# A change to a kernel

A Trainium2 kernel in raw Bass. Each change is traced through the code before it is run; then its result is given, and at the end why.

## The inputs

The reference program's inputs, by name, type and shape:

~~~text
x: float32 [12500, 256]
src: int32 [200000]
dst: int32 [200000]
edge_attr3_1x1: float32 [200000, 1, 1]
L0_gnn_W: float32 [256, 256]
L0_gnn_w_att_src: float32 [1, 4, 64]
L0_gnn_w_att_dst: float32 [1, 4, 64]
L0_ffn_router_w1: float32 [256, 128]
L0_ffn_router_b1: float32 [128]
L0_ffn_router_w2: float32 [128, 6]
L0_ffn_router_b2: float32 [6]
L0_ffn_expert_w1: float32 [6, 256, 256]
L0_ffn_expert_b1: float32 [6, 256]
L0_ffn_expert_w2: float32 [6, 256, 256]
L0_ffn_expert_b2: float32 [6, 256]
L0_ffn_expert_w3: float32 [6, 256, 256]
L0_ffn_expert_b3: float32 [6, 256]
~~~

## The kernel

This version passes the check below. Parts that the changes do not touch are left out, as marked.

~~~python
import numpy as np
import concourse.bass as bass
from concourse import mybir
from contextlib import ExitStack
F32 = mybir.dt.float32
BF16 = mybir.dt.bfloat16
I32 = mybir.dt.int32
U16 = mybir.dt.uint16
ALU = mybir.AluOpType
ACT = mybir.ActivationFunctionType
AX = mybir.AxisListType
P = 128
N, D = 12500, 256
HEADS, OUT = 4, 64
E = 200000
GT = 8
GE = GT * P
NG = -(-E // GE)
EP = NG * GE
NB = -(-N // P)
NBD = NB + 1
LASTROWS = N - (NB - 1) * P
NPAIR = NB // 2
ROW = D + HEADS
LINE = D + 2 * HEADS
NX = 6
RH = 128
RING = 4
NCH = NG // RING
CI = 6
NI = NG + NB - 1
HI = CI // 2
NSLOT = NCH * CI
NW = NSLOT + 4
SUMS_AT = 0
LOOK_AT = SUMS_AT + 4 * NW
NODE_AT = LOOK_AT + 2 * NW
READY = NODE_AT + 2 * NW
NIT = NSLOT // HI
DUE = READY + NIT + 2
REL = DUE + NIT + 1
PLAN = REL + NG
HB = 7
NQ = NB // HB
ER = 98
EW = EP // ER
PAD_DST = 99999.0
PAD_16 = 60000.0
EPS = 1e-5
SLOPE = 0.2
SPREAD = 60.0
AR = 16
WAITING = 4
TINY = 1e-37
YW = D + 8
TILE = 2 * P
NT = NBD - 1 + NX - 1
BEYOND = 65536.0
RSQRT_BITS = float(0x5f3759df)
assert NG % RING == 0 and NQ * HB == NB and NQ % 2 == 0 and NCH * CI >= NI and EW == 2 * GE and NB % 2 == 0
def not_negative(engine, into, word):
    engine.reg_alu(into, word, 0, ALU.max)
def identity(nc, ident, done, count):
    nc.gpsimd.memset(ident[:, :], 0.0).then_inc(done, 1)
    nc.gpsimd.wait_ge(done, count + 1)
    nc.gpsimd.affine_select(out=ident[:, :], in_=ident[:, :], compare_op=ALU.not_equal, fill=1.0,
                            base=0, pattern=[[-1, P]], channel_multiplier=1).then_inc(done, 1)
class Steps:
    def __init__(self, engine, sem, base=0):
        self.engine, self.sem, self.base, self.n = engine, sem, base, 0
    def did(self, instruction):
        instruction.then_inc(self.sem, 1)
        self.n += 1
    def settle(self):
        self.engine.wait_ge(self.sem, self.base + self.n)
def layer_norm_steps(nc, st, raw, stats, mv, rs, normed, n, ln_asked, ln_given, nth, free=None):
    dve = nc.vector
    v, r, t = rs
    for i in range(n):
        st.did(dve.bn_stats(stats[:, i, :], raw[:, i, :]))
    st.settle()
    st.did(dve.memset(t[:, 0:n], 0.0))
    for i in range(n):
        st.did(dve.bn_aggr(mv[:, i, :], stats[:, i, :]))
    st.settle()
    dve.tensor_scalar(v[:, 0:n], mv[:, 0:n, 1], EPS, None, ALU.add).then_inc(ln_asked, 1)
    dve.wait_ge(ln_given, nth)
    st.did(dve.tensor_tensor(t[:, 0:n], r[:, 0:n], r[:, 0:n], ALU.mult))
    st.settle()
    st.did(dve.tensor_tensor(t[:, 0:n], t[:, 0:n], v[:, 0:n], ALU.mult))
    st.settle()
    st.did(dve.tensor_scalar(t[:, 0:n], t[:, 0:n], -0.5, 1.5, ALU.mult, ALU.add))
    st.settle()
    st.did(dve.tensor_tensor(t[:, 0:n], t[:, 0:n], r[:, 0:n], ALU.mult))
    if free is not None:
        dve.wait_ge(*free)
    st.settle()
    for i in range(n):
        st.did(dve.tensor_scalar(normed[:, i, :], raw[:, i, :], mv[:, i, 0:1], t[:, i:i + 1],
                                 ALU.subtract, ALU.mult))
def rsqrt_guess(nc, n, v, r, asked, given, between, nth):
    act = nc.scalar
    act.wait_ge(asked, nth)
    act.activation(r[:, 0:n], v[:, 0:n], ACT.Ln).then_inc(between, 1)
    act.wait_ge(between, nth)
    act.activation(r[:, 0:n], r[:, 0:n], ACT.Exp, scale=-0.5).then_inc(given, 1)
def sort_edges(nc, K, edges, sorted_edges):
    NT = EP // P
    with ExitStack() as ctx:
        sb = lambda n, s, d=F32: ctx.enter_context(nc.sbuf_tensor("so_" + n, s, d))
        rows, wide = sb("rows", [ER, 3, EW]), sb("wide", [ER, EW, 4])
# ... lines 112 to 139 left out
        def _(pool):
            unsorted = pool.value_load(K.unsorted[0:1, 0:1], min_val=0, max_val=1)
            with pool.If(unsorted > 0):
# ... lines 143 to 147 left out
                with pool.Fori(0, NT) as t:
                    pool.wait_ge(to_place, t + 1)
                    pool.sem_inc(made, 1)
                    nc.gpsimd.indirect_dma_start(sorted_edges, bass.IndirectOffsetOnAxis(ap=at_i[:, 0:1], axis=0),
# ... lines 152 to 212 left out
def exact_bounds(nc, K, table, sched):
    BIG = 3e38
    with ExitStack() as ctx:
        sb = lambda n, s, d=F32: ctx.enter_context(nc.sbuf_tensor("xb_" + n, s, d))
        rows, drow, idx = sb("rows", [P, GT, LINE]), sb("drow", [P, GE]), sb("idx", [P, GT], I32)
        off, masked = sb("off", [P, GE]), sb("masked", [P, HEADS * P])
        top, most = sb("top", [P, HEADS, GT]), sb("most", [P, HEADS])
        node_max, up = sb("node_max", [P, NBD, HEADS]), sb("up", [P, NBD, HEADS])
        ps = ctx.enter_context(nc.psum_tensor("xb_ps", [P, 512], F32))
        names = ("row_in", "idx_in", "idx_seen", "gathered", "steps", "spread", "masked_", "done")
        row_in, idx_in, idx_seen, gathered, steps, spread, maxed, done = [
# ... lines 224 to 229 left out
        def _(sp):
            far = sp.value_load(K.far_apart[0:1, 0:1], min_val=0, max_val=1)
            reg = sp.alloc_register("xb_sp_g")
            with sp.If(far > 0):
                sp.sem_inc(done, 1)
                with sp.Fori(0, NI) as k:
                    g = word(sp, reg, k, 0, NG - 1)
# ... lines 237 to 241 left out
        def _(pool):
            far = pool.value_load(K.far_apart[0:1, 0:1], min_val=0, max_val=1)
            reg = pool.alloc_register("xb_pool_g")
            with pool.If(far > 0):
                with pool.Fori(0, NI) as k:
                    g = word(pool, reg, k, 0, NG - 1)
                    pool.wait_ge(done, k + 1)
                    pool.sem_inc(idx_seen, 1)
                    nc.gpsimd.tensor_copy(idx[:, :], K.src_col[:, bass.ds(g, 1), :].rearrange("p a j -> p (a j)"))\
# ... lines 251 to 253 left out
                    for j in range(GT):
                        nc.gpsimd.indirect_dma_start(rows[:, j, :], None, table,
                                                     bass.IndirectOffsetOnAxis(ap=idx[:, j:j + 1], axis=0),
                                                     bounds_check=N - 1).then_inc(gathered, 16)
        @block.tensor
        def _(pe):
            far = pe.value_load(K.far_apart[0:1, 0:1], min_val=0, max_val=1)
            with pe.If(far > 0):
                with pe.Fori(0, NI) as k:
                    pe.wait_ge(gathered, 16 * GT * (k + 1))
                    for j in range(GT):
                        if j:
                            pe.wait_ge(maxed, k * GT + j)
# ... lines 267 to 271 left out
        def _(dve):
# ... lines 273 to 275 left out
            with dve.If(far > 0):
# ... lines 277 to 279 left out
                PER = 4 + 2 * GT
                with dve.Fori(0, NI) as k:
# ... lines 282 to 288 left out
                    for j in range(GT):
                        dve.wait_ge(spread, k * GT + j + 1)
# ... lines 291 to 309 left out
def edge_tables(nc, edges, K, sched):
    with ExitStack() as ctx:
# ... lines 312 to 322 left out
        item_cmp, group_cmp, pair_cmp = sb("icmp", [P, 320]), sb("gcmp", [P, NG]), sb("pcmp", [NPAIR, 2 * NCH])
# ... lines 324 to 326 left out
        rel = sb("rel", [1, NG])
        pairs = sb("pairs", [1, 2 * NCH])
# ... lines 329 to 361 left out
        def _(pe):
# ... lines 363 to 384 left out
            nc.tensor.matmul(psB[0:1, 0:NG], ones[0:NB, :], group_cmp[0:NB, :],
# ... lines 386 to 390 left out
            nc.tensor.matmul(psB[0:1, 0:2 * NCH], ones[0:NPAIR, :], pair_cmp[:, :],
                             start=True, stop=True).then_inc(summed, 1)
        @block.vector
        def _(dve):
# ... lines 395 to 409 left out
            for n in range(12):
                a, j0 = n // 4, 4 * (n % 4)
                dve.wait_ge(turned, n + 1)
                out = (K.src_col, K.dst_col, K.dist_col)[a]
                to = out.rearrange("p (q s) j -> p s j q", s=2)[:, j0 // GT, j0 % GT:j0 % GT + 4, :]
# ... lines 415 to 430 left out
            st.did(v.tensor_scalar(group_cmp[0:NB, :], kk[0:NB, 0:NG], first[0:NB, 0:1], None, ALU.is_ge))
# ... lines 432 to 438 left out
            st.did(v.tensor_scalar(flat_g[:, :], flat_g[:, :], 0.0, float(NG - 1), ALU.max, ALU.min))
# ... lines 440 to 445 left out
            st.did(v.scalar_tensor_tensor(rel[:, :], kk[0:1, 0:NG], 1.0, psB[0:1, 0:NG], ALU.add, ALU.add))
# ... lines 447 to 450 left out
            st.did(v.tensor_scalar(pair_cmp[:, :], kk[0:NPAIR, 0:2 * NCH], float(HI), float(HI - 1), ALU.mult, ALU.add))
# ... lines 452 to 456 left out
            st.did(v.tensor_copy(pairs[:, :], psB[0:1, 0:2 * NCH]))
# ... lines 458 to 469 left out
            st.did(v.tensor_copy(tab[:, READY + 1:READY + 2 * NCH], pairs[:, 0:2 * NCH - 1]))
            st.did(v.tensor_scalar(tab[:, DUE + 1:DUE + NIT], pairs[:, 0:NIT - 1], -float(WAITING), 0.0, ALU.add, ALU.max))
            st.did(v.tensor_copy(tab[:, REL + RING:REL + NG], rel[:, 0:NG - RING]))
# ... lines 473 to 476 left out
def lookup_table(nc, K):
    with ExitStack() as ctx:
# ... lines 479 to 484 left out
        steps, asked, turned = [ctx.enter_context(nc.semaphore("lt_" + n)) for n in ("steps", "asked", "turned")]
# ... lines 486 to 525 left out
def constants(nc, K, W, att_src, att_dst):
    with ExitStack() as ctx:
# ... lines 528 to 533 left out
        loaded, made, steps = [ctx.enter_context(nc.semaphore("c_" + n)) for n in names]
# ... lines 535 to 728 left out
                    nc.scalar.activation(K.scores[:, bass.ds(i, 1), :].rearrange("p a b -> p (a b)"),
                                         psF[k][:, D + HEADS:D + 3 * HEADS], ACT.Copy).then_inc(scored, 1)
            rsqrt = lambda q: rsqrt_guess(nc, HB, rs[0], rs[1], asked, given, between, q + 1)
            rsqrt(0)
            make_rows(0, 0, None)
            make_rows(1, 1, None)
            with act.Fori(1, LAST) as it:
                make_rows(2 * it, 0, it)
                make_rows(2 * it + 1, 1, it)
            make_rows(2 * LAST, 0, LAST)
            make_rows(2 * LAST + 1, 1, LAST, more=False)
        @block.tensor
        def _(pe):
            def multiply(q, h, first=0):
                def turn(u):
                    k = (h * HB + u) % 2
                    for c in range(2):
                        t = nc.tensor.transpose(psT[k][:, c * P:(c + 1) * P], xn[h][:, u, c * P:(c + 1) * P],
                                                K.ident[:, :])
                    t.then_inc(turned, 1)
                pe.wait_ge(normed, q + 1)
                turn(0)
                for u in range(HB):
                    i = q * HB + u
                    k = (h * HB + u) % 2
                    if u + 1 < HB:
                        turn(u + 1)
                    pe.wait_ge(copied, i + 1)
                    if u >= 2 or not first:
                        pe.wait_ge(row_made, i - 1)
                        pe.wait_ge(scored, i - 1)
                    for c in range(2):
                        m = nc.tensor.matmul(psF[k][:, 0:D + 3 * HEADS], xT[k][:, c * P:(c + 1) * P], K.wcat[:, c, :],
                                             start=(c == 0), stop=(c == 1))
                    m.then_inc(multiplied, 1)
            multiply(0, 0, first=1)
            multiply(1, 1)
            with pe.Fori(1, LAST) as it:
                multiply(2 * it, 0)
                multiply(2 * it + 1, 1)
            pe.wait_ge(e_compared, 1)
            nc.tensor.matmul(psN[0:1, 0:2], ones[:, :], some[:, :], start=True, stop=True).then_inc(e_counted, 1)
            multiply(2 * LAST, 0)
            multiply(2 * LAST + 1, 1)
def main_stage(nc, K, table, x, sched, ydram, w, out):
    rw1, rb1, rw2, rb2 = w[0:4]
    with ExitStack() as ctx:
        def sb(n, s, d=F32):
            return ctx.enter_context(nc.sbuf_tensor("m_" + n, s, d))
        def sem(n):
            return ctx.enter_context(nc.semaphore("m_" + n))
        rows = sb("rows", [P, RING, GT, LINE])
        drow = sb("drow", [P, RING, GE], U16)
        by_edge = [sb(f"by_edge{i}", [P, GT, P]) for i in range(3)]
        by_node = [sb(f"by_node{i}", [P, GE], BF16) for i in range(3)]
        apart = [sb(f"apart{i}", [P, GE], BF16) for i in range(3)]
        one = sb("one", [P, 1])
        z = [sb(f"z{i}", [P, GT, HEADS]) for i in range(3)]
        e_sum = [sb(f"e_sum{i}", [P, GT, 8]) for i in range(3)]
        e_both = [sb(f"e_both{i}", [P, GT, 8]) for i in range(3)]
        msg = [sb(f"msg{i}", [P, GT, ROW]) for i in range(3)]
        sums = sb("sums", [P, AR, ROW])
        r1, rb = sb("r1", [P, 2, RH]), sb("rb", [P, 1])
        r2 = sb("r2", [P, NX])
        none = sb("none", [P, 2])
        xb, x1 = [sb(n, [P, 2, D]) for n in ("xb", "x1")]
        y = sb("y", [P, 2, YW])
        den, stats, mv = sb("den", [P, 2, HEADS]), sb("stats", [P, 2, 6]), sb("mv", [P, 2, 2])
        var, inv, newton = [sb(n, [P, 2]) for n in ("var", "inv", "newton")]
        yT = sb("yT", [P, 2, 2 * P])
        rhT = sb("rhT", [P, 2 * P])
        plan = sb("plan", [1, PLAN], I32)
        less_base = sb("less_base", [P, NBD])
        look_parts = sb("look_parts", [P, NBD, 24], BF16)
        look_full = sb("look_full", [P, NBD, 8])
        look_rest = sb("look_rest", [P, NBD, 8])
        bank = lambda n: ctx.enter_context(nc.psum_tensor("m_" + n, [P, 512], F32))
        psA = [bank(f"A{i}") for i in range(3)]
        psE = [bank(f"E{i}") for i in range(3)]
        psT, psR = bank("T"), bank("R")
        ps_logits = psR[:, 320:336].rearrange("p (i n) -> p i n", n=8)
        wd = [a[:, 320:320 + GT * HEADS].rearrange("p (j h) -> p j h", h=HEADS) for a in psA]
        in_block = [a[:, 384:384 + GT] for a in psA]
        gathered = [sem(f"gathered{i}") for i in range(RING)]
        spread_row = [sem(f"spread_row{i}") for i in range(RING)]
        gathers_seen = sem("gathers_seen")
        group_ready, edge_onehots, looked_up = sem("group_ready"), sem("edge_onehots"), sem("looked_up")
        scored, exped, weighted = sem("scored"), sem("exped"), sem("weighted")
        summed, added = sem("summed"), sem("added")
        parts_added, both_added, relative = sem("parts_added"), sem("both_added"), sem("relative")
        z_kept, wd_made, slot_free = sem("z_kept"), sem("wd_made"), sem("slot_free")
        asked, given, between = sem("asked"), sem("given"), sem("between")
        plan_in, look_steps = sem("plan_in"), sem("look_steps")
        light_steps, apart_made, node_onehots = sem("light_steps"), sem("apart_made"), sem("node_onehots")
        weights_in, ready = sem("weights_in"), sem("ready")
        x_in, y_made, y_turned, y_copied = sem("x_in"), sem("y_made"), sem("y_turned"), sem("y_copied")
        rh_made, rh_copied, logits, lg_copied = sem("rh_made"), sem("rh_copied"), sem("logits"), sem("lg_copied")
        x1_stored, y_stored = sem("x1_stored"), sem("y_stored")
        block = ctx.enter_context(nc.Block("main"))
        @block.sync
        def _(sp):
            sp.dma_start(plan[:, :], sched).then_inc(plan_in, 16)
            def spread(at, i):
                sp.dma_start(drow[:, i, :], K.dst_row[bass.ds(at, GE)].partition_broadcast(P))\
                  .then_inc(spread_row[i], 16)
            def announce(c, i):
                sp.wait_ge(gathered[i], 16 * GT * (c + 1))
                sp.sem_inc(gathers_seen, 1)
                sp.wait_ge(spread_row[i], 16 * (c + 1))
                sp.sem_inc(group_ready, 1)
            for i in range(RING):
                spread(i * GE, i)
            sp.dma_start(r1[:, :, :], rw1.rearrange("(c p) n -> p c n", p=P)).then_inc(weights_in, 16)
            sp.dma_start(r2[:, :], rw2).then_inc(weights_in, 16)
            sp.dma_start(rb[:, :], rb1.rearrange("(p a) -> p a", a=1)).then_inc(weights_in, 16)
            for i in range(RING - 1):
                announce(0, i)
            sp.wait_ge(plan_in, 16)
            regs = [sp.alloc_register(f"sp_rel{i}") for i in range(RING)]
            until = [sp.alloc_register(f"sp_until{i}") for i in range(RING)]
            with sp.Fori(1, NCH) as c:
                sp.load(regs, plan[0:1, bass.ds(c * RING + REL, RING)])
                for r, word in zip(until, regs):
                    not_negative(sp, r, word)
                rel = [sp.snap(r, min_val=1, max_val=NI + 1) for r in until]
                for i in range(RING):
                    at = sp.snap((c * RING + i) * GE)
                    sp.wait_ge(weighted, rel[i])
                    sp.sem_inc(slot_free, 1)
                    spread(at, i)
                    if i:
                        announce(c, i - 1)
                    else:
                        announce(c - 1, RING - 1)
# ... lines 863 to 868 stand in the diff
                        rows[:, g % RING, j, :], None, table,
                        bass.IndirectOffsetOnAxis(ap=K.src_col[:, g, j:j + 1], axis=0)).then_inc(gathered[g % RING], 16)
            for g in range(NG):
# ... lines 872 to 878 stand in the diff
        @block.vector
        def _(dve):
            v = nc.vector
            HALF = GT // 2
            CASES = ((0, slice(0, GT)), (1, slice(HALF, GT)), (2, slice(0, HALF)))
            flat = lambda t: t.rearrange("p a n -> p (a n)")
            words = [[dve.alloc_register(f"dve_word{q}{i}") for i in range(4)] for q in range(3)]
            groups = [dve.alloc_register(f"dve_group{q}") for q in range(3)]
            done, ready_pairs, due_pairs, due_word = [dve.alloc_register("dve_" + n) for n in ("done", "ready", "due", "due_word")]
            def fetch(q, k):
                dve.load(words[q], plan[0:1, bass.ds(k * 4 + SUMS_AT, 4)])
                not_negative(dve, groups[q], words[q][1])
            def rows_of(q):
                group = dve.snap(groups[q], min_val=0, max_val=NG - 1)
                return group, rows[:, bass.ds(group % RING, 1), :, :].rearrange("p a j n -> p (a j) n")
            def number_in_block(q):
                block = dve.snap(words[q][2], min_val=0, max_val=NB)
                group = dve.snap(groups[q], min_val=0, max_val=NG - 1)
                v.tensor_scalar(in_block[q], K.dst_col[:, bass.ds(group, 1), :].rearrange("p a j -> p (a j)"),
                                less_base[:, bass.ds(block, 1)], None, ALU.add).then_inc(relative, 1)
            def edge_onehot(k, q):
                half = dve.snap(words[q][3], min_val=0, max_val=2)
                for case, tiles in CASES:
                    with dve.If(half == case):
                        n = tiles.stop - tiles.start
                        dve.wait_ge(relative, k + 1)
                        v.tensor_tensor(by_edge[q][:, tiles, :], in_block[q][:, tiles].unsqueeze(2).broadcast_to([P, n, P]),
                                        K.row[:, :].unsqueeze(1).broadcast_to([P, n, P]), ALU.is_equal)\
                         .then_inc(edge_onehots, 1)
            def add_parts(k, q):
                dve.wait_ge(looked_up, k + 1)
                v.tensor_reduce(e_sum[q][:, :, :], psE[q][:, 0:GT * 24].rearrange("p (j n c) -> p j c n", n=3, c=8),
                                AX.X, ALU.add).then_inc(parts_added, 1)
            def add_score(k, q):
                group, rws = rows_of(q)
                dve.wait_ge(group_ready, group + 1)
                dve.wait_ge(parts_added, k + 1)
                v.tensor_tensor(e_both[q][:, :, :], e_sum[q][:, :, :], rws[:, :, D:LINE], ALU.add).then_inc(both_added, 1)
            def larger_score(k, q):
                dve.wait_ge(both_added, k + 1)
                v.tensor_tensor(z[q][:, :, :], e_both[q][:, :, 0:HEADS], e_both[q][:, :, HEADS:8], ALU.max)\
                 .then_inc(scored, 1)
            def item(k, i):
                after = (i + 1) % 3
                add_parts(k + 1, after)
                add_score(k + 1, after)
                group, rws = rows_of(i)
                dve.wait_ge(exped, k + 1)
                v.tensor_tensor(wd[i], msg[i][:, :, D:ROW], flat(K.dist_col[:, bass.ds(group, 1), :])
                                .unsqueeze(2).broadcast_to([P, GT, HEADS]), ALU.mult).then_inc(wd_made, 1)
                larger_score(k + 1, after)
                half = dve.snap(words[i][3], min_val=0, max_val=2)
                for case, tiles in CASES:
                    with dve.If(half == case):
                        dve.wait_ge(wd_made, k + 1)
                        v.tensor_tensor(
                            msg[i][:, tiles, 0:D].rearrange("p j (h n) -> p j h n", h=HEADS),
                            rws[:, tiles, 0:D].rearrange("p j (h n) -> p j h n", h=HEADS),
                            wd[i][:, tiles, :].unsqueeze(3).broadcast_to([P, tiles.stop - tiles.start, HEADS, OUT]),
                            ALU.mult).then_inc(weighted, 1)
                before = dve.snap(words[i][0], min_val=0, max_val=NB)
                fetch((i + 2) % 3, k + 2)
                number_in_block(after)
                add_sums(k, before, after)
                edge_onehot(k + 1, after)
            def add_sums(k, before, q):
                dve.wait_ge(summed, k + 2)
                dve.wait_ge(added, k + 1)
                to = flat(sums[:, bass.ds(before % AR, 1), :])
                v.tensor_tensor(to, to, psA[q][:, 0:ROW], ALU.add).then_inc(added, 1)
            A_STEPS, L_STEPS = 11, 16
            def take_sums(pair, adds):
                st = Steps(dve, light_steps, pair * L_STEPS)
                both = sums[:, bass.ds((pair % (AR // 2)) * 2, 2), :]
                dve.wait_ge(added, adds)
                st.did(v.tensor_scalar(den[:, :, :], both[:, :, D:ROW], TINY, None, ALU.max))
                st.settle()
                st.did(v.reciprocal(den[:, :, :], den[:, :, :]))
                dve.wait_ge(x1_stored, 16 * (pair + 1))
                st.settle()
                for i in range(2):
                    st.did(v.tensor_tensor(
                        x1[:, i, :].rearrange("p (h n) -> p h n", h=HEADS),
# ... lines 962 to 1054 left out
        def _(act):
# ... lines 1056 to 1068 left out
            def onehot(k, i, early=False):
                g = act.snap(groups[i], min_val=0, max_val=NG - 1)
# ... lines 1071 to 1076 left out
                a.activation(apart[i][:, :], drow[:, bass.ds(g % RING, 1), :].rearrange("p a n -> p (a n)"), ACT.Abs,
# ... lines 1078 to 1180 left out
        def _(pe):
# ... lines 1182 to 1186 left out
            def look_up(k, i, b):
                pe.wait_ge(node_onehots, k + 1)
                for j in range(GT):
# ... lines 1190 to 1193 left out
            def sum_up(k, i, half):
                for case, tiles in ((0, range(GT)), (1, range(GT // 2, GT)), (2, range(GT // 2))):
# ... lines 1196 to 1285 left out
def experts(nc, K, ydram, w, out):
# ... lines 1287 to 1290 left out
    with ExitStack() as ctx:
        def sb(n, s, d=F32):
            return ctx.enter_context(nc.sbuf_tensor("x_" + n, s, d))
        def sem(n):
            return ctx.enter_context(nc.semaphore("x_" + n))
# ... lines 1296 to 1300 left out
        sel, before = sb("sel", [P, NB, NX], BF16), sb("before", [P, NB, NX], BF16)
# ... lines 1302 to 1314 left out
        YR, CR = 8, 3
# ... lines 1316 to 1322 left out
        loaded, made, steps, bias_in = sem("loaded"), sem("made"), sem("steps"), sem("bias_in")
        exp_asked, exp_given = sem("exp_asked"), sem("exp_given")
        sel_made, cnt_made, cntb_made, before_made, ranked = [
            sem(n) for n in ("sel_made", "cnt_made", "cntb_made", "before_made", "ranked")]
        gates_made, gates_stored = sem("gates_made"), sem("gates_stored")
        low_ready, low_by_pool, low_by_act, low_by_dve, low_apart, high_made, mapped, slots_made = [
            sem(n) for n in ("low_ready", "low_by_pool", "low_by_act", "low_by_dve", "low_apart", "high_made", "mapped",
                             "slots_made")]
        gathered = [sem(f"gathered{i}") for i in range(YR)]
        scattered, turned, y_copied = sem("scattered"), sem("turned"), sem("y_copied")
        l1_done, l2_done, l3_done = sem("l1_done"), sem("l2_done"), sem("l3_done")
        h1_made, h2_made, biased, weighed, con_made = [sem(n) for n in ("h1_made", "h2_made", "biased", "weighed", "con_made")]
        c1_made, c2_made, c3_made = sem("c1_made"), sem("c2_made"), sem("c3_made")
# ... lines 1336 to 1357 left out
        def _(pool):
# ... lines 1359 to 1371 left out
            def gather(t):
                for i in range(2):
                    g.indirect_dma_start(yr[t % YR][:, i, :], None, ydram,
                                         bass.IndirectOffsetOnAxis(ap=from_i[:, 2 * t + i:2 * t + i + 1], axis=0))\
                     .then_inc(gathered[t % YR], 16)
            def scatter(t):
# ... lines 1378 to 1380 left out
                for i in range(2):
                    g.indirect_dma_start(out, bass.IndirectOffsetOnAxis(ap=to_i[:, 2 * t + i:2 * t + i + 1], axis=0),
# ... lines 1383 to 1603 left out
        def _(pe):
# ... lines 1605 to 1621 left out
            def turn(t):
                pe.wait_ge(gathered[t % YR], 32 * (t // YR + 1))
# ... lines 1624 to 1662 left out
def gnn_ffn_kernel(nc, x, src, dst, dist, W, att_src, att_dst, *rest):
    *w, out = rest
    K = Kept()
# ... lines 1666 to 1670 left out
    K.edges = edges
    K.dst_row = nc.dram_tensor("dst_row", [EP], U16).ap()
    with ExitStack() as ctx:
        sb = lambda n, s, d=F32: ctx.enter_context(nc.sbuf_tensor(n, s, d))
        K.ident, K.row = sb("ident", [P, P]), sb("row", [P, P])
        K.nid, K.base = sb("nid", [P, NBD]), sb("base", [P, NBD])
        K.far_apart, K.unsorted = sb("far_apart", [1, 1], I32), sb("unsorted", [1, 1], I32)
        K.look = sb("look", [P, NBD, 2 * HEADS])
        K.src_col = sb("src_col", [P, NG, GT], I32)
        K.lg = sb("lg", [P, NB, NX])
        K.dst_col, K.dist_col = sb("dst_col", [P, NG, GT]), sb("dist_col", [P, NG, GT])
# ... lines 1682 to 1711 left out
~~~

## The check

Each version is built for the chip and then run in the instruction-level simulator with its race detector on. The run must end, and the outputs must be finite and agree with the reference within bounds. A version can fail by a data race, a semaphore race, a deadlock, NaN or inf, wrong values, a read of memory that it has not written, or a refusal by the build. The simulator fills memory that was never written with NaN and refuses most reads of bytes that still belong to an earlier tile.

## Change 1, to the kernel above

~~~diff
--- before.py
+++ after.py
@@ -863,6 +863,7 @@
             announce(NCH - 1, RING - 1)
         @block.gpsimd
         def _(pool):
+            UNDERWAY = 2
             def gather(g):
                 for j in range(GT):
                     nc.gpsimd.indirect_dma_start(
@@ -872,7 +873,7 @@
                 if g >= RING:
                     pool.wait_ge(slot_free, g - RING + 1)
                 if g:
-                    pool.wait_ge(gathered[(g - 1) % RING], 16 * GT * ((g - 1) // RING + 1))
+                    pool.wait_ge(gathered[(g - 1) % RING], 16 * (GT * ((g - 1) // RING + 1) - UNDERWAY))
                 gather(g)
             for i in range(RING):
                 pool.wait_ge(gathered[i], 16 * GT * NCH)
~~~

### Trace

1. The diff has two hunks.
- Hunk 1 adds the Python constant `UNDERWAY = 2` in the gpsimd block. It touches no buffer.
- Hunk 2 changes the wait before `gather(g)` on `gathered[(g - 1) % RING]`. The count goes from `16 * GT * (c + 1)` to `16 * (GT * (c + 1) - 2)`, with c = (g-1)//RING. It touches the four `gathered` semaphores and, indirectly, the `rows` slots. No shape, tile or PSUM bank changes.

2. Who increments `gathered`? `gather(g)` issues GT = 8 indirect DMAs, each writing `rows[:, g % RING, j, :]` and each ending in `.then_inc(gathered[g % RING], 16)`. One group adds 128. No wait stands between the eight, so all eight can be in flight together on the Pool queue.

3. First trips.
- g = 0: no wait, and eight DMAs go out on `gathered[0]`.
- g = 1: the old wait was `gathered[0] >= 128`, the new one is 16*(8-2) = 96.
- g = 2 and g = 3: `gathered[1] >= 96` and `gathered[2] >= 96`.
- g = 4: `slot_free >= 1`, then `gathered[3] >= 96`.
- g = 5: `slot_free >= 2`, then `gathered[0] >= 16*(16-2) = 224`.

Middle trip g = 101: c = 25, semaphore 0, value 16*(208-2) = 3296 of 3328.
Last trip: NG = ceil(200000/1024) = 196, so g = 195. Its wait is on semaphore 194 % 4 = 2 with c = 48, value 16*(392-2) = 6240 of 6272. Every value is reachable, since its increments were issued earlier.

4. Can a slot now be overwritten early? For g = 4 the slot is 0. Pool waits for `slot_free >= 1`, which SP raises only after `sp.wait_ge(weighted, rel[i])`. SP's `announce(0, 0)` has already passed `gathered[0] >= 128`. In general `announce(c - 1, i)` precedes the `slot_free` increment for group c*RING + i. For i = RING-1 the call `announce(c - 1, RING - 1)` comes at i = 0 of the same trip. The old round has therefore landed before the slot is refilled. The `rows` reuse is closed by `slot_free`, not by the altered wait.

5. Can a consumer read a partly landed group? DVE's `add_score` waits for `group_ready >= group + 1`. SP raises that only after `sp.wait_ge(gathered[i], 16 * GT * (c + 1))`, the full total of the round. Round c+1 increments cannot mix in, because step 4 puts them behind `slot_free`. The data path stays ordered, and the values would be right.

6. What does the altered wait itself observe? At g = 1 eight DMAs are outstanding on `gathered[0]`, worth 128, and the wait asks for 96. Does one fixed set of increments meet it? If DMAs complete in issue order, j = 0..5 do. The Trainium skill, in its DMA page, says that DMAs through one engine and queue are not ordered in completion and that nothing orders them across the 16 SDMA engines. It also says each participating engine posts its own +1. So 96 can be made of j = 0..5 in full, of j = 2..7 in full, or of partial counts from all eight. The page warns that an intermediate value does not tell which bytes have landed.

7. Does something outside pin those increments? Between DMA j = 0 and j = 7 of a group no other wait stands on Pool, and SP's wait for 128 is on another engine and does not gate Pool's 96. At g = 4, `slot_free >= 1` proves that groups 0..2 have landed, but not group 3, on which the wait for 96 falls. At g = 5, `slot_free >= 2` likewise proves nothing about group 4, the subject of 224. The suspicion stands on every trip from g = 1. The old value was the total of everything issued so far on that semaphore, which only all of it can meet. The new value is two DMAs short.

8. Deadlock: the new waits are weaker than the old ones, and the closing loop still waits for `16 * GT * NCH` = 6272 with NCH = 49. No cycle is added.

9. Queue load: after the wait, up to two of the earlier group can be underway with the eight new ones. At g = 2 and g = 3, where Pool does not wait on `slot_free`, older groups could also leave stragglers. The descriptor carveout is finite, but the Trainium skill gives no count that this load would exceed.

10. Weighing. The data accesses remain ordered by `group_ready` and `slot_free`, so neither a data race nor wrong values follow. What remains is a wait for 96 of 128 unordered DMA increments, first at g = 1: a wait that different increments can meet. It is present on every schedule, and a detector that tracks semaphore increments should report it there. Only a detector that takes one queue's completions as ordered, or ignores waits that protect nothing, would let it pass. The forecast is a semaphore race.

Verdict before the run: it fails with a semaphore race (chance of passing: 27 in 100).

### Result

The version failed with a semaphore race.

~~~text
SemaphoreRace: Pool (I-2427) waits for semaphore $160 m_gathered0 >= 96, which can be met by Pool (I-2403) (incremented it to 16), Pool (I-2406) (incremented it to 32), Pool (I-2409) (incremented it to 48), Pool (I-2412) (incremented it to 64), Pool (I-2415) (incremented it to 80), Pool (I-2418) (incremented it to 96) and also by Pool (I-2409) (incremented it to 48), Pool (I-2412) (incremented it to 64), Pool (I-2415) (incremented it to 80), Pool (I-2418) (incremented it to 96), Pool (I-2421) (incremented it to 112), Pool (I-2424) (incremented it to 128): on hardware the wait may pass after either.
~~~

## Trying a fix

Steps 6 and 7 found this fault: `m_gathered0 >= 96` is the wait before `gather(1)`, placed after all eight +16 increments. The message's two sets, 16..96 and 48..128, are j = 0..5 and 2..7. The repair waits for the full total, but after two newer gathers are issued.

~~~diff
--- before.py
+++ after.py
@@ -867,4 +867,6 @@
             def gather(g):
                 for j in range(GT):
+                    if g and j == UNDERWAY:
+                        pool.wait_ge(gathered[(g - 1) % RING], 16 * GT * ((g - 1) // RING + 1))
                     nc.gpsimd.indirect_dma_start(
                         rows[:, g % RING, j, :], None, table,
@@ -873,6 +875,4 @@
                 if g >= RING:
                     pool.wait_ge(slot_free, g - RING + 1)
-                if g:
-                    pool.wait_ge(gathered[(g - 1) % RING], 16 * (GT * ((g - 1) // RING + 1) - UNDERWAY))
                 gather(g)
             for i in range(RING):
~~~

Each Pool wait now needs every increment issued so far on its semaphore, and group g + 3 adds to that semaphore only later in Pool's order. Two gathers stay underway across each wait, on the next semaphore. Slot reuse still rests on `slot_free`, and no wait needs an unissued gather. Up to ten gathers may be queued, eight old and two new, which is within the bound the change already allowed for adjacent groups. A second fault seems unlikely. Chance of passing: 92 in 100.

The patched version passed the check.

The run confirms that waiting for the full total, two gathers later, removes the race; the patched version was not run on a chip. It cures the fault. It gives up part of the overlap: gathers 2 to 7 of a group now wait for all of the previous group. "Each Pool wait" is too wide, since `slot_free` waits count SP's increments, and the two newer gathers may, not must, "stay underway". No other printed wait needs mending.

## Why change 1 failed

The deciding rule, from the message and from the Trainium skill's DMA page, is that these DMAs complete in no fixed order, so a wait must count every increment on its semaphore that is ordered neither after the wait nor after the increments that the wait counts. Before the change, Pool asked for the full total of the previous group before each new one, which only one set of increments could meet.

On a chip the printed data path would likely be unharmed (not run): `group_ready` follows SP's full-count wait, and a slot is refilled only behind `slot_free`. The ambiguous wait guarded only Pool's pacing. Whether the looser pacing could overfill the descriptor carveout was not tested.

The trace in hindsight. The forecast was right. Steps 6 and 7 decided it, and both hold: different increments can meet the count, and no other wait pins them. Recounted, 96, 224, 3296 of 3328 and 6240 of 6272 all hold.

Step 9 is false in "up to two of the earlier group can be underway". The wait leaves 32 of 128 increments missing, and each engine posts its own +1, so the missing ones can be spread over all eight DMAs: up to eight may be unfinished, as step 6's own "partial counts from all eight" implies. The patched version bounds this by asking for the full total before the third gather of the next group.

The result settles step 10's doubt about the detector for this wait: it does not take the increments of one queue's DMAs on the shared semaphore as ordered, and it reports a wait that guards only pacing.

To carry over. When a wait on a semaphore shared by several in-flight DMAs is lowered below the total issued on it, check whether a different subset could meet the count; to keep some DMAs underway, issue the newer ones on another semaphore first, and then wait for the older semaphore's full total.
